# A change to a kernel

A Trainium2 kernel in raw Bass. Each change is traced through the code before it is run; then its result is given, and at the end why.

## The inputs

The reference program's inputs, by name, type and shape:

~~~text
L0_attn_a_x: float32 [1, 1024, 256]
L0_attn_a_norm_w: float32 [256]
L0_attn_a_wq: float32 [2048, 256]
L0_attn_a_wk: float32 [2048, 256]
L0_attn_a_wv: float32 [2048, 256]
L0_attn_a_wo: float32 [256, 2048]
L0_attn_a_qA: float32 [16, 256]
L0_attn_a_qB: float32 [2048, 16]
L0_attn_a_kA: float32 [16, 256]
L0_attn_a_kB: float32 [2048, 16]
L0_attn_a_vA: float32 [16, 256]
L0_attn_a_vB: float32 [2048, 16]
L0_attn_a_oA: float32 [16, 2048]
L0_attn_a_oB: float32 [256, 16]
L0_attn_b_Wq: float32 [256, 2048]
L0_attn_b_Wk: float32 [256, 512]
L0_attn_b_Wv: float32 [256, 512]
L0_attn_b_Wo: float32 [2048, 256]
L0_ffn_gate_w: float32 [16, 256]
L0_ffn_w_gate: float32 [16, 176, 256]
L0_ffn_w_up: float32 [16, 176, 256]
L0_ffn_w_down: float32 [16, 256, 176]
L0_ffn_sw_gate: float32 [352, 256]
L0_ffn_sw_up: float32 [352, 256]
L0_ffn_sw_down: float32 [256, 352]
~~~

## The kernel

This version passes the check below. Parts that the changes do not touch are left out, as marked.

~~~python
from contextlib import ExitStack
import numpy as np
import concourse.bass as bass
from concourse import mybir
F32 = mybir.dt.float32
F32R = mybir.dt.float32r
BF16 = mybir.dt.bfloat16
U32 = mybir.dt.uint32
ALU = mybir.AluOpType
ACT = mybir.ActivationFunctionType
AX = mybir.AxisListType
P = 128
T = 1024
NT = T // P
D = 256
NC = D // P
HALF = 512
LN_EPS = 1e-5
RMS_EPS = 1e-6
# ... lines 20 to 29 stand in the diff
DB = 64
CHB = 12
NE = 16
# ... lines 33 to 40 left out
WO_RING = 4
# ... lines 42 to 54 left out
def build(nc, d, out):
    ctx = ExitStack()
    with ctx:
        def sb(name, shape, dt=F32, c=ctx):
            return c.enter_context(nc.sbuf_tensor(name, shape, dt))
        sem = Sems(nc, ctx)
# ... lines 61 to 68 stand in the diff
        norm_w = sb("norm_w", [P, NC])
        stats = sb("stats", [P, NT, 6])
# ... lines 71 to 74 left out
        rope = sb("rope", [P, 2, T])
        ra = sb("ra", [P, 2, HALF])
        rb = sb("rb", [P, 2, HALF])
        own = ExitStack()
# ... lines 79 to 101 left out
            cinv = sb("cinv", [P, NT], c=own)
        ot = sb("ot", [P, 2, HA, HALF])
# ... lines 104 to 121 stand in the diff
            maska = sb("maska", [P, 2, KW], BF16, own)
# ... lines 123 to 131 stand in the diff
        own = ExitStack()
        with own:
            wb = sb("wb", [P, NC, 3 * P], c=own)
# ... lines 135 to 140 stand in the diff
            kh = sb("kh", [P, 2, 2, T], F32R, own)
            wvb_hi = qh[:, 1, 0, :].rearrange("p (c n) -> p c n", c=NC)
            wvb_lo = qh[:, 1, 1, :].rearrange("p (c n) -> p c n", c=NC)
# ... lines 144 to 165 left out
        def after(engine, name, n):
            if not isinstance(n, int) or n > 0:
                engine.wait_ge(sem(name), n)
# ... lines 169 to 187 left out
        def _(sp):
            for n in range(NT // 2):
                sp.dma_start(x[:, 2 * n:2 * n + 2, :],
                             d["x"][2 * n:2 * n + 2].rearrange("t p d -> p t d")).then_inc(sem(f"x_loaded{n}"), 16)
# ... lines 192 to 207 stand in the diff
            def out_proj(s, w, lora):
                if s == "a":
                    sp.wait_ge(sem("a_weff"), HA)
                else:
                    sp.wait_ge(sem("b_rot"), 6 * NG)
                if lora:
                    sp.dma_start(ob[:, :], d["ob"]).then_inc(sem(f"{s}_ob_loaded"), 16)
                for h in range(HA):
                    u = h % WO_RING
# ... lines 217 to 224 stand in the diff
                    if guard:
                        sp.wait_ge(sem(f"{s}_w_hi"), since(s, "w_hi") + j - 1)
                        sp.wait_ge(sem(f"{s}_w_lo"), since(s, "w_lo") + j - 1)
                    sp.dma_start(wf[:, u, :], d["wf"][j]).then_inc(sem(f"{s}_wf_loaded{u}"), 16)
                load(0, 0, False)
                sp.dma_start(wg[:, :, :], d["wg"]).then_inc(sem(f"{s}_consts"), 16)
                load(1, 1, False)
                sp.wait_ge(sem(f"{before}_oacc"), 2 * HA)
                sp.dma_start(iota[:, :, :], d["iota"]).then_inc(sem(f"{s}_iota"), 16)
# ... lines 234 to 239 left out
            sp.dma_start(wvb[:, :, :], d["wvb"]).then_inc(sem("b_wv_loaded"), 16)
            sp.dma_start(wb[:, :, :], d["wb"][0]).then_inc(sem("wb_loaded"), 16)
            sp.dma_start(rope[:, :, :], d["rope_b"]).then_inc(sem("b_consts"), 16)
            sp.dma_start(maskb[:, :], d["maskb"]).then_inc(sem("b_consts"), 16)
            def load_group(g):
                sp.wait_ge(sem("b_w_hi"), g)
                sp.wait_ge(sem("b_w_lo"), g)
                sp.dma_start(wb[:, :, :], d["wb"][g]).then_inc(sem("wb_loaded"), 16)
            def swap(n, r):
                sp.wait_ge(sem("b_raw"), n + 1)
                for src, dst in ((32, 0), (0, 32), (96, 64), (64, 96)):
                    sp.dma_start(rb[dst:dst + 32, r, :], raw[src:src + 32, r, :]).then_inc(
# ... lines 252 to 264 left out
            for n in range(NT // 2):
                sp.wait_ge(sem("g_added"), since("g", "added") + n + 1)
                sp.dma_start(out[2 * n:2 * n + 2].rearrange("t p d -> p t d"),
                             x[:, 2 * n:2 * n + 2, :]).then_inc(sem("stored"), 16)
            sp.wait_ge(sem("stored"), 16 * (NT // 2))
# ... lines 270 to 281 stand in the diff
                for t in range(4 * half, 4 * half + 4):
                    dve.wait_ge(me, since(s, "ln") + 4 * half + t + 1)
# ... lines 284 to 293 left out
            def normalized(s, half):
                dve.wait_ge(sem(f"{s}_rstd"), since(s, "rstd") + half + 1)
                for t in range(4 * half, 4 * half + 4):
                    v.tensor_scalar(z[:, t, :], x[:, t, :], mv[:, t, 0:1],
                                    rstd[:, 1 if s == "a" else 0, t:t + 1],
                                    ALU.subtract, ALU.mult).then_inc(sem(f"{s}_z"), 1)
# ... lines 300 to 305 left out
                for half in range(2):
                    normalized("a", half)
# ... lines 308 to 314 stand in the diff
                                                     scalar=norm_w[:, q % 2:q % 2 + 1], in1=hi,
                                                     op0=ALU.mult, op1=ALU.subtract)
# ... lines 317 to 319 left out
            def residual(s, half):
                if s in ("f", "g"):
                    dve.wait_ge(sem(f"{s}_down"), since(s, "down") + (HALF_0_DONE, 2 * NJ)[half])
                else:
                    dve.wait_ge(sem(f"{s}_oacc"), HA * (half + 1))
# ... lines 325 to 333 left out
            def add_norm(h):
                if h == 0:
                    dve.wait_ge(sem("a_zt"), 4)
                for t in (2 * h, 2 * h + 1):
                    v.tensor_scalar(z[:, t, :], x[:, t, :], mv[:, t, 0:1], rstd[:, 0, t:t + 1],
                                    ALU.subtract, ALU.mult).then_inc(sem("a_zz"), 1)
# ... lines 340 to 342 left out
            def rope_piece(bank, r, half, swaps):
                at = slice(HALF * half, HALF * half + HALF)
                v.tensor_tensor(ra[:, r, :], ps[:, bank, :], rope[:, 0, at], ALU.mult)
                for src, dst, n in swaps:
                    last = v.tensor_tensor(rb[dst:dst + n, r, :], ps[src:src + n, bank, :],
                                           rope[src:src + n, 1, at], ALU.mult)
                return last
            first_norm()
# ... lines 351 to 363 stand in the diff
                last.then_inc(sem("a_weff"), 1)
            def rope_a(h, piece):
# ... lines 366 to 369 left out
            def row_max(h, u, n):
                dve.wait_ge(sem("a_scores"), 4 * h + n + 1)
                after(dve, "a_exp", 4 * h + n - 3)
                bank = 2 + (n + 2 * u) % 4
                v.tensor_reduce(nmax[:, 2 * n:2 * n + 2], ps[:, bank, 0:2 * KW].rearrange("p (t k) -> p t k", t=2),
                                AX.X, ALU.max, negate=True).then_inc(sem("a_max"), 1)
            def row_inv(h, n):
                dve.wait_ge(sem("a_exp"), 4 * h + n + 1)
# ... lines 378 to 386 stand in the diff
                    elif kind == "max":
                        row_max(h, (u + dh) % 2, n)
                    elif kind == "inv":
# ... lines 390 to 401 stand in the diff
                                       in1=wo[:, h % WO_RING, :], op0=ALU.mult,
                                       op1=ALU.add).then_inc(sem("a_woe"), 1)
            def out_weight_lo(s, h):
                dve.wait_ge(sem(f"{s}_wo_hi"), h + 1)
                v.tensor_tensor(wos[:, h, 1, :], woe[:, h % 2, :] if s == "a" else wo[:, h % WO_RING, :],
                                wos[:, h, 0, :].bitcast(F32), ALU.subtract).then_inc(sem(f"{s}_wo_lo"), 1)
            def out_lo(s, half, h):
                n = HA * half + h
                dve.wait_ge(sem(f"{s}_ot_hi"), n + 1)
                v.tensor_tensor(ot_lo[:, n % OT_RING, :], ot[:, half, h, :], ot_hi[:, n % OT_RING, :].bitcast(F32),
                                ALU.subtract).then_inc(sem(f"{s}_ot_lo"), 1)
# ... lines 413 to 423 stand in the diff
                        residual(s, 0)
                    elif h == 3:
                        mean_square(nxt, s, 0)
# ... lines 427 to 430 left out
                    elif h == 9:
                        dve.wait_ge(sem(f"{nxt}_wg_hi"), since(nxt, "wg_hi") + 1)
                        v.tensor_tensor(wg_lo[:, :, :], wg[:, :, :], wg_hi[:, :, :].bitcast(F32),
                                        ALU.subtract).then_inc(sem(f"{nxt}_wg_lo"), 1)
                    elif h == 10:
# ... lines 436 to 443 stand in the diff
                                ALU.subtract).then_inc(sem(f"{s}_w_lo"), 1)
            out_proj("a", "f")
            def ffn(s, before):
# ... lines 447 to 453 left out
                def w_lo(j, slot, u):
                    ffn_weight_lo(s, j, slot, u)
# ... lines 456 to 460 left out
                def route_top(half):
# ... lines 462 to 466 left out
                    v.tensor_tensor(ex[:, four, :], lg[:, four, :], top[:, four, 0:1].broadcast_to([P, 4, NE]),
                                    ALU.subtract).then_inc(sem(f"{s}_shifted"), 1)
# ... lines 469 to 490 left out
                def step(k, half, b, routed, between=None):
                    dve.wait_ge(sem(f"{s}_silu"), since(s, "silu") + k + 1)
                    if routed:
                        v.tensor_tensor(sg[:, b, :], sg[:, b, :], cwu[:, HALF * half:HALF * half + HALF],
                                        ALU.mult).then_inc(sem(f"{s}_sgc"), 1)
                        dve.wait_ge(sem(f"{s}_sgc"), since(s, "sgc") + k + 1 - HEAD_STEPS)
                    dve.wait_ge(sem(f"{s}_u"), since(s, "u") + k + 1)
                    if not isinstance(k, int) or k >= 2:
                        dve.wait_ge(sem(f"{s}_h_hi"), since(s, "h_hi") + k - 1)
                    v.tensor_tensor(hf[:, b, :], ps[:, 2 + b, :], sg[:, b, :], ALU.mult).then_inc(sem(f"{s}_h"), 1)
                    if between is not None:
                        between()
                    dve.wait_ge(sem(f"{s}_h_hi"), since(s, "h_hi") + k + 1)
                    if not isinstance(k, int) or k >= 2:
                        dve.wait_ge(sem(f"{s}_down"), since(s, "down") + k - 1)
                    v.tensor_tensor(h_lo[:, b, :], hf[:, b, :], h_hi[:, b, :].bitcast(F32),
                                    ALU.subtract).then_inc(sem(f"{s}_h_lo"), 1)
# ... lines 508 to 513 left out
                step(0, 0, 0, False, lambda: logits_out(0))
                route_top(0)
# ... lines 516 to 522 stand in the diff
                route_top(1)
                step(4, 1, 0, False)
# ... lines 525 to 529 left out
                v.tensor_copy(cwu[:, HALF:T], ps[:, 2, :]).then_inc(sem(f"{s}_c_1"), 1)
# ... lines 531 to 594 left out
            def pt_lo_b(h, s):
                c = CHB * h + s
                first, n = chunk_columns(s)
# ... lines 598 to 650 left out
        def _(pool):
            g_ = nc.gpsimd
# ... lines 653 to 659 left out
            norm("a", 0)
# ... lines 661 to 669 stand in the diff
                if piece == 0:
                    after(pool, "a_scores", 4 * h - 4)
                at = HALF * (piece % 2)
                dst = qr[:, u, at:at + HALF] if piece < 2 else kr[:, u, PAD + at:PAD + at + HALF]
                g_.tensor_tensor(dst, ra[:, piece % 2, :], rb[:, piece % 2, :], ALU.add).then_inc(sem("a_rot"), 1)
# ... lines 675 to 681 stand in the diff
                for kind, dh, n in steps_a(("w_lo", "rotate", "norm"), i, u):
# ... lines 683 to 692 left out
            def w_lo_b(g):
                pool.wait_ge(sem("b_w_hi"), g + 1)
                after(pool, "b_proj", 6 * g)
                g_.tensor_tensor(wb_lo[:, :, :], wb[:, :, :], wb_hi[:, :, :].bitcast(F32),
                                 ALU.subtract).then_inc(sem("b_w_lo"), 1)
            def rot_b(n, piece, r=None):
                half = piece % 2
                r = half if r is None else r
                pool.wait_ge(sem(f"b_swapped{r}"), 64 * (n // 2 + 1) if isinstance(n, int) else 32 * n + 64 - 32 * half)
# ... lines 702 to 745 left out
        def _(act):
# ... lines 747 to 753 stand in the diff
                                            scale=norm_w[:, q % 2:q % 2 + 1])
                    else:
                        ins = s_.copy(xt_hi[:, q % 2, at], ps[:, bank + q % 2, :])
                    ins.then_inc(sem(f"{s}_xt_hi"), 1)
# ... lines 758 to 775 stand in the diff
                after(act, "a_inv", 4 * h + n - 3)
# ... lines 777 to 791 stand in the diff
                n = HA * half + h
                act.wait_ge(sem(f"{s}_ot"), OT_READY[s] * (h + 1))
                after(act, f"{s}_oacc", n - OT_RING + 1)
                s_.copy(ot_hi[:, n % OT_RING, :], ot[:, half, h, :]).then_inc(sem(f"{s}_ot_hi"), 1)
            def out_weight_hi(s, h):
                if s == "a":
                    act.wait_ge(sem("a_woe"), h + 1)
                    s_.copy(wos[:, h, 0, :], woe[:, h % 2, :]).then_inc(sem("a_wo_hi"), 1)
                else:
# ... lines 801 to 824 stand in the diff
                out_hi(s, 1, 1)
                for h in range(HA):
                    if h + 2 < HA:
                        out_hi(s, 1, h + 2)
                    if h == 6:
                        act.wait_ge(sem(f"{nxt}_consts"), since(nxt, "consts") + 16)
                        s_.copy(wg_hi[:, :, :], wg[:, :, :]).then_inc(sem(f"{nxt}_wg_hi"), 1)
                    elif h == 7:
                        ffn_weight_hi(nxt, 0, 0, 0)
                    elif h == 11:
# ... lines 835 to 840 stand in the diff
                    act.wait_ge(sem(f"{s}_down"), since(s, "down") + 2 * j - 5)
                elif j >= RING:
                    act.wait_ge(sem(f"{s}_down"), since(s, "down") + LAST_STEP[j - RING] + 1)
                s_.copy(wf_hi[:, slot, :], wf[:, u, :]).then_inc(sem(f"{s}_w_hi"), 1)
            out_proj("a", "f")
            def w_hi_b(g):
                act.wait_ge(sem("wb_loaded"), 16 * (g + 1))
                after(act, "b_proj", 6 * g)
                s_.copy(wb_hi[:, :, :], wb[:, :, :]).then_inc(sem("b_w_hi"), 1)
            def ffn(s, before):
# ... lines 851 to 854 left out
                def w_hi(j, slot, u):
                    return lambda: ffn_weight_hi(s, j, slot, u)
                def step(k, b, between=None):
                    act.wait_ge(sem(f"{s}_g"), since(s, "g") + k + 1)
                    if not isinstance(k, int) or k >= 2:
                        act.wait_ge(sem(f"{s}_h"), since(s, "h") + k - 1)
                    s_.activation(sg[:, b, :], ps[:, b, :], ACT.Silu).then_inc(sem(f"{s}_silu"), 1)
                    if between is not None:
                        between()
                    act.wait_ge(sem(f"{s}_h"), since(s, "h") + k + 1)
                    if not isinstance(k, int) or k >= 2:
                        act.wait_ge(sem(f"{s}_down"), since(s, "down") + k - 1)
                    s_.copy(h_hi[:, b, :], hf[:, b, :]).then_inc(sem(f"{s}_h_hi"), 1)
# ... lines 868 to 874 stand in the diff
                act.wait_ge(sem(f"{s}_shifted"), since(s, "shifted") + 2)
                s_.activation(ex[:, :, :], ex[:, :, :], ACT.Exp).then_inc(sem(f"{s}_ex"), 1)
# ... lines 877 to 879 left out
                s_.copy(cwu[:, 0:HALF], ps[:, 0, :]).then_inc(sem(f"{s}_c_0"), 1)
# ... lines 881 to 885 left out
                for k, j, half in TAIL:
                    n = SPLIT_IN_TAIL.get(k)
                    step(k, k % 2, None if n is None else w_hi(n, n % RING, n % 2))
                    if s == "f":
                        if k == HALF_0_DONE - 2:
                            act.wait_ge(sem("b_wv_loaded"), 16)
                            s_.copy(wvb_hi[:, :, :], wvb[:, :, :]).then_inc(sem("b_wv_hi"), 1)
# ... lines 893 to 925 left out
            def pt_hi_b(h, s):
                c = CHB * h + s
                first, n = chunk_columns(s)
# ... lines 929 to 937 left out
                for kind, dh, i in steps(("exp", "pt_hi", "o_low", "raw", "high"), g, hh):
# ... lines 939 to 997 left out
        def _(pe):
            t_ = nc.tensor
            def mm(o, l, r, start=True, stop=True):
                return t_.matmul(o, l, r, start=start, stop=stop)
            def norm(s, half, bank):
                for q in range(2 * half, 2 * half + 2):
                    for m in range(4):
                        t = 4 * (q // 2) + m
                        pe.wait_ge(sem(f"{s}_z"), since(s, "z") + t + 1)
                        last = t_.transpose(ps[:, bank + q % 2, P * m:P * m + P], z[:, t, P * (q % 2):P * (q % 2) + P],
                                            idf[:, :])
                    last.then_inc(sem(f"{s}_zt"), 1)
            def three(o, lhs, rhs, first=True, last=True):
                terms = [(lhs(c, a), rhs(c, b)) for c in range(NC) for a, b in ((0, 0), (0, 1), (1, 0))]
                for n, (l, r) in enumerate(terms):
# ... lines 1013 to 1032 stand in the diff
                    pe.wait_ge(sem("a_w_lo"), h + 1)
                if piece >= 2:
                    pe.wait_ge(sem("a_mul"), 4 * h + piece - 1)
# ... lines 1036 to 1042 stand in the diff
                      lambda c, a: (wqk_hi, wqk_lo)[a][:, u, c, w, :],
                      lambda c, b: xt(b, c, at, HALF)).then_inc(sem("a_qk"), 1)
            def values(i, piece):
                if piece == 0:
                    pe.wait_ge(sem("a_w_lo"), 2 * i + 2)
# ... lines 1048 to 1058 stand in the diff
                if n == 0:
                    pe.wait_ge(sem("a_rot"), 4 * h + 4)
# ... lines 1061 to 1064 left out
                bank = 2 + (n + 2 * u) % 4
                for m in range(2):
# ... lines 1067 to 1069 left out
                    last = mm(o, idb[:, :], maska[:, 0 if t == 0 else 1, :], False, True)
                last.then_inc(sem("a_scores"), 1)
# ... lines 1072 to 1099 stand in the diff
                    h = 2 * i + u + dh
                    if kind == "lora":
# ... lines 1102 to 1115 left out
            def out_proj(s, nxt):
                def step(half, h):
                    n = HA * half + h
                    if half == 0:
                        pe.wait_ge(sem(f"{s}_wo_lo"), h + 1)
                    pe.wait_ge(sem(f"{s}_ot_lo"), n + 1)
                    for m in range(4):
                        o = ps[:, ACC[s][half] + m // 2, D * (m % 2):D * (m % 2) + D]
                        for k, (a, w) in enumerate(((0, 0), (0, 1), (1, 0))):
                            ins = t_.matmul(o, (ot_hi, ot_lo)[a][:, n % OT_RING, P * m:P * m + P], wos[:, h, w, :],
                                            start=h == 0 and k == 0 and m % 2 == 0, stop=h == HA - 1 and k == 2,
# ... lines 1127 to 1135 stand in the diff
                    step(1, h)
# ... lines 1137 to 1139 left out
            def ffn(s, before):
                def logits_low(half):
                    pe.wait_ge(sem(f"{s}_xt_lo"), since(s, "xt_lo") + 2 * half + 2)
                    if half == 0:
                        pe.wait_ge(sem(f"{s}_wg_lo"), since(s, "wg_lo") + 1)
                    three(ps[0:NE, ACC[s][half], :], lambda c, a: (wg_hi, wg_lo)[a][:, c, :],
                          lambda c, b: xt(b, c, HALF * half, HALF)).then_inc(sem(f"{s}_logits_t"), 1)
                def logits_turned(half):
                    pe.wait_ge(sem(f"{s}_lgs"), since(s, "lgs") + half + 1)
                    for t in range(4 * half, 4 * half + 4):
                        last = t_.transpose(ps[:, ACC[s][half] + 1, NE * (t % 4):NE * (t % 4) + NE],
                                            lgs[:, P * t:P * t + P], idf[0:NE, 0:NE])
                    last.then_inc(sem(f"{s}_logits"), 1)
                def up(k, j, slot, half, b):
                    pe.wait_ge(sem(f"{s}_w_lo"), since(s, "w_lo") + j + 1)
# ... lines 1155 to 1157 left out
                    three(ps[:, b, :], lambda c, a: (wf_hi, wf_lo)[a][:, slot, P * c:P * c + P],
                          lambda c, p: xt(p, c, at, HALF)).then_inc(sem(f"{s}_g"), 1)
# ... lines 1160 to 1163 left out
                def down(k, slot, half, b, first=False, last=False):
                    pe.wait_ge(sem(f"{s}_h_lo"), since(s, "h_lo") + k + 1)
                    for m in range(4):
                        o = ps[:, ACC[s][half] + m // 2, D * (m % 2):D * (m % 2) + D]
                        for n, (a, w) in enumerate(((0, 0), (0, 1), (1, 0))):
                            ins = t_.matmul(o, (h_hi, h_lo)[a][:, b, P * m:P * m + P],
                                            (wf_hi, wf_lo)[w][:, slot, 2 * D:3 * D],
                                            start=first and n == 0 and m % 2 == 0, stop=last and n == 2,
                                            skip_group_check=True)
# ... lines 1173 to 1188 left out
                for t in range(NT):
                    last = t_.transpose(ps[:, 2 * (t // 4), P * (t % 4):P * (t % 4) + P],
# ... lines 1191 to 1238 left out
            def scores(h, g, kp, hh, i):
# ... lines 1240 to 1244 left out
                bank = 2 * (i % 2)
# ... lines 1246 to 1253 left out
            def turn(h, par, s):
# ... lines 1255 to 1260 left out
                first, n = chunk_columns(s)
                base = 4 if s < 8 else 0
                for m in range(first, first + n):
                    last = t_.transpose(ps[:, 4 + s % 2, P * m:P * m + P],
                                        pb(par, base + m)[:, P * block:P * block + P], idf[:, :])
                last.then_inc(sem("b_turned"), 1)
            def products(h, g, gp, hh, s):
                c = CHB * h + s
                first, n = chunk_columns(s)
                bank = 6 if s < 8 else 7
# ... lines 1271 to 1344 left out
    for kind in kinds:
        piece = kind in PIECES
# ... lines 1347 to 1358 left out
DUE_A = {
    "scores": [-2814, -2697, 374, 3456],
    "max": [-5526, -2751, -703, 2846],
    "exp": [-3466, -584, -433, 2074],
    "inv": [-3918, -2077, 933, 3313],
    "norm": [-1286, 252, 5740, 8099],
    "turn": [3024, 3161, 3794, 7608],
    "pt": [1207, 1472, 2634, 7879],
    "products": [3717, 5961, 10934, 11408],
    "qk": [-11595, -10158, -8812, -6881],
    "rope": [-12107, -11071, -10381, -8168],
    "rotate": [-10532, -8716, -2282, -2146],
    "o_out": [6909, 10401],
    "lora": [-23336],
# ... lines 1373 to 1380 stand in the diff
    found = []
    for kind in kinds:
        for n, due in enumerate(DUE_A[kind]):
            if kind in PAIRED:
                behind, at = divmod(due - 10000 * u, 20000)
                if at >= 10000:
                    continue
                exists = not isinstance(i, int) or 0 <= i - behind < HA // 2
            else:
                behind, at = divmod(due, 10000)
                exists = not isinstance(i, int) or 0 <= 2 * i + u - behind < HA
# ... lines 1392 to 1397 stand in the diff
def pieces_before(g, hh):
    done = sum(due < 10000 * hh + DUE["products"][8] for due in DUE["proj"])
    return 6 * g + 6 + (0 if isinstance(g, int) and g == NG - 1 else done)
def chunk_columns(slot):
    first = max(0, slot - 4) if slot < 8 else slot - 8
# ... lines 1403 to 1406 left out
ACC = {"a": (6, 4), "f": (6, 4), "b": (4, 6), "g": (4, 6)}
# ... lines 1408 to 1427 left out
def loads(n, u, each):
    return (each // 2) * n + each - (each // 2) * u
def rope_table(half, copies, scale, by_source):
    inv = (1.0 / 10000.0 ** (np.arange(half, dtype=np.float32) / half)).astype(np.float32)
# ... lines 1432 to 1437 left out
def kernel(**inputs):
# ... lines 1439 to 1446 left out
    m["idf"] = np.eye(P, dtype=f)
    m["idb"] = np.eye(P, dtype=f).astype(bf16)
# ... lines 1449 to 1462 stand in the diff
    seen = (k > q) & (k <= q + WIN)
# ... lines 1464 to 1491 left out
~~~

## The check

Each version is built for the chip and then run in the instruction-level simulator with its race detector on. The run must end, and the outputs must be finite and agree with the reference within bounds. A version can fail by a data race, a semaphore race, a deadlock, NaN or inf, wrong values, a read of memory that it has not written, or a refusal by the build. The simulator fills memory that was never written with NaN and refuses most reads of bytes that still belong to an earlier tile.

## Change 1, to the kernel above

~~~diff
--- before.py
+++ after.py
@@ -20,10 +20,11 @@
 HA = 16
 WIN = 64
 PAD = WIN
-TP = PAD + T + PAD
-NV = TP // P
 KW = WIN + P
 RANK = 16
+LR = 3 * RANK
+LO = 64
+OR = 80
 LORA_SCALE = 1.0 / RANK
 NG = 8
 QPG = 4
@@ -61,8 +62,8 @@
         ps = ctx.enter_context(nc.psum_tensor("ps", [P, 8, HALF], F32))
         x = sb("x_res", [P, NT, D])
         z = sb("z", [P, NT, D])
-        xt_hi = sb("xt_hi", [P, NC, TP], F32R)
-        xt_lo = sb("xt_lo", [P, NC, TP], F32R)
+        xt_hi = sb("xt_hi", [P, NC, T], F32R)
+        xt_lo = sb("xt_lo", [P, NC, T], F32R)
         yt = sb("yt", [P, 2 * NC, HALF])
         idf = sb("idf", [P, P])
         idb = sb("idb", [P, P], BF16)
@@ -104,18 +105,21 @@
         own = ExitStack()
         with own:
             wa = sb("wa", [P, 2, NC, 3, P], c=own)
-            lb = sb("lb", [3 * RANK, 2, 3 * P], c=own)
-            la = sb("la", [3 * RANK, NC, P], c=own)
-            wef = sb("wef", [P, 2, NC, 3, P], c=own)
+            lb = sb("lb", [P, 2, 3 * P], c=own)
+            lb_hi = sb("lb_hi", [P, 2, 3 * P], F32R, own)
+            lb_lo = sb("lb_lo", [P, 2, 3 * P], F32R, own)
+            la = sb("la", [P, NC, P], c=own)
+            las = sb("las", [P, NC, P], F32R, own)
+            wef = sb("wef", [P, NC, 3, P], c=own)
             wqk_hi = sb("wqk_hi", [P, 2, NC, 2, P], F32R, own)
             wqk_lo = sb("wqk_lo", [P, 2, NC, 2, P], F32R, own)
             wv_hi = sb("wv_hi", [P, NC, 2, P], F32R, own)
             wv_lo = sb("wv_lo", [P, NC, 2, P], F32R, own)
             qr = sb("qr", [P, 2, T], c=own)
             kr = sb("kr", [P, 2, PAD + T], c=own)
-            va = sb("va", [P, 2, NV, 2, P], c=own)
+            va = sb("va", [P, 2, NT, 2, P], c=own)
             pa = sb("pa", [P, NT, 2 * P], c=own)
-            pta = sb("pta", [P, 2, HALF], c=own)
+            pta = sb("pta", [P, 2, NT * KW], c=own)
             nmax = sb("nmax", [P, NT], c=own)
             rsum = sb("rsum", [P, NT], c=own)
             rinv = sb("rinv", [P, NT], c=own)
@@ -123,9 +127,10 @@
         own = ExitStack()
         with own:
             wo = sb("wo", [P, WO_RING, D], c=own)
-            oa = sb("oa", [RANK, WO_RING, P], c=own)
-            ob = sb("ob", [RANK, D], c=own)
+            ob = sb("ob", [OR, D], c=own)
+            ob_s = sb("ob_s", [OR, D], F32R, own)
             woe = sb("woe", [P, 2, D], c=own)
+            oa_s = sb("oa_s", [OR, HA, P], F32R, own)
             ot_hi = sb("ot_hi", [P, OT_RING, HALF], F32R, own)
             ot_lo = sb("ot_lo", [P, OT_RING, HALF], F32R, own)
             wos = sb("wos", [P, HA, 2, D], F32R, own)
@@ -135,6 +140,7 @@
             wb_hi = sb("wb_hi", [P, NC, 3 * P], F32R, own)
             wb_lo = sb("wb_lo", [P, NC, 3 * P], F32R, own)
             wvb = yt[:, 0:NC, :]
+            oa = yt[0:OR, :, :].rearrange("p a n -> p (a n)").rearrange("p (h d) -> p h d", h=HA)
             vb = ot[:, 0, :, :].rearrange("p (g k) (t d) -> p g k t d", k=2, d=DB)[:, :, 1, :, :]
             raw = sb("raw", [P, 2, HALF], c=own)
             qh = sb("qh", [P, 2, 2, T], F32R, own)
@@ -192,16 +198,17 @@
             sp.dma_start(idf[:, :], d["idf"]).then_inc(sem("ident_loaded"), 16)
             sp.dma_start(idb[:, :], d["idb"]).then_inc(sem("ident_loaded"), 16)
             sp.dma_start(norm_w[:, :], d["norm_w"]).then_inc(sem("ident_loaded"), 16)
-            sp.dma_start(la[:, :, :], d["la"]).then_inc(sem("a_consts"), 16)
+            sp.dma_start(la[:, :, :], d["la"]).then_inc(sem("a_la_loaded"), 16)
             sp.dma_start(maska[:, :, :], d["maska"]).then_inc(sem("a_consts"), 16)
             sp.dma_start(rope[:, :, :], d["rope_a"]).then_inc(sem("a_consts"), 16)
             def load_head(h, u, guard):
                 if guard:
                     sp.wait_ge(sem("a_weff"), h - 1)
+                sp.dma_start(lb[:, u, :], d["lb"][h]).then_inc(sem(f"lb_loaded{u}"), 16)
                 sp.dma_start(wa[:, u, :, :, :], d["wa"][h]).then_inc(sem(f"wa_loaded{u}"), 16)
-                sp.dma_start(lb[:, u, :], d["lb"][h]).then_inc(sem(f"wa_loaded{u}"), 16)
             load_head(0, 0, False)
             load_head(1, 1, False)
+            sp.dma_start(oa, d["oa"]).then_inc(sem("oa_loaded"), 16)
             with sp.Fori(1, HA // 2) as i:
                 for u in range(2):
                     load_head(2 * i + u, u, True)
@@ -217,8 +224,6 @@
                     if h >= WO_RING:
                         sp.wait_ge(sem(f"{s}_woe" if lora else f"{s}_wo_lo"), h - WO_RING + 1)
                     sp.dma_start(wo[:, u, :], d[w][h]).then_inc(sem(f"{s}_wo_loaded{u}"), 16)
-                    if lora:
-                        sp.dma_start(oa[:, u, :], d["oa"][h]).then_inc(sem(f"{s}_wo_loaded{u}"), 16)
             def ffn(s, before):
                 sp.wait_ge(sem(f"{before}_oacc"), HA)
                 def load(j, u, guard):
@@ -270,12 +275,8 @@
         @block.vector
         def _(dve):
             v = nc.vector
-            v.memset(xt_hi[:, :, 0:PAD].bitcast(F32), 0.0)
-            v.memset(xt_hi[:, :, PAD + T:TP].bitcast(F32), 0.0)
-            v.memset(xt_lo[:, :, 0:PAD].bitcast(F32), 0.0)
-            v.memset(xt_lo[:, :, PAD + T:TP].bitcast(F32), 0.0)
             v.memset(kr[:, :, 0:PAD], 0.0)
-            v.memset(pa[:, :, KW:2 * P], 0.0)
+            v.memset(pa[:, :, 0:WIN], 0.0)
             v.memset(negh[:, :, :], -0.5).then_inc(sem("padded"), 1)
             def variance(s, half):
                 me = sem(f"{s}_ln")
@@ -308,7 +309,7 @@
             def norm_lo(s, half, bank):
                 for q in range(2 * half, 2 * half + 2):
                     dve.wait_ge(sem(f"{s}_xt_hi"), since(s, "xt_hi") + q + 1)
-                    at = slice(PAD + HALF * (q // 2), PAD + HALF * (q // 2) + HALF)
+                    at = slice(HALF * (q // 2), HALF * (q // 2) + HALF)
                     hi = xt_hi[:, q % 2, at].bitcast(F32)
                     if s == "a":
                         ins = v.scalar_tensor_tensor(out=xt_lo[:, q % 2, at], in0=ps[:, bank + q % 2, :],
@@ -351,13 +352,17 @@
             dve.wait_ge(sem("ident_loaded"), 48)
             norm_lo("a", 0, 0)
             norm_lo("a", 1, 2)
+            def low_rank_lo(h, u):
+                dve.wait_ge(sem("a_lb_hi"), h + 1)
+                v.tensor_tensor(lb_lo[0:LO, u, :], lb[0:LO, u, :], lb_hi[0:LO, u, :].bitcast(F32),
+                                ALU.subtract).then_inc(sem("a_lb_lo"), 1)
             def weff(h, u):
                 dve.wait_ge(sem("a_lora"), h + 1)
-                dve.wait_ge(sem(f"wa_loaded{u}"), loads(h, u, 32))
-                after(dve, "a_w_hi", h - 1)
-                after(dve, "a_w_lo", h - 1)
+                dve.wait_ge(sem(f"wa_loaded{u}"), loads(h, u, 16))
+                after(dve, "a_w_hi", h)
+                after(dve, "a_w_lo", h)
                 for c in range(NC):
-                    last = v.scalar_tensor_tensor(out=wef[:, u, c, :, :].rearrange("p m d -> p (m d)"),
+                    last = v.scalar_tensor_tensor(out=wef[:, c, :, :].rearrange("p m d -> p (m d)"),
                                                   in0=ps[:, c, 0:3 * P], scalar=LORA_SCALE,
                                                   in1=wa[:, u, c, :, :].rearrange("p m d -> p (m d)"),
                                                   op0=ALU.mult, op1=ALU.add)
@@ -378,9 +383,17 @@
                 after(dve, "a_pn", 4 * h + n - 3)
                 v.reciprocal(rinv[:, 2 * n:2 * n + 2], rsum[:, 2 * n:2 * n + 2]).then_inc(sem("a_inv"), 1)
             def head_a(i, ip, u):
-                for kind, dh, n in steps_a(("weff", "rope", "max", "inv"), i, u):
+                if isinstance(i, int) and 2 * i + u == HA - 1:
+                    dve.wait_ge(sem("a_oa_hi"), 1)
+                    v.tensor_tensor(oa_s[LO:OR, :, :], oa[LO:OR, :, :], oa_s[LO:OR, :, :].bitcast(F32),
+                                    ALU.subtract).then_inc(sem("a_oa_lo"), 1)
+                    v.tensor_tensor(ob_s[32:LO, :], ob[32:LO, :], ob_s[32:LO, :].bitcast(F32),
+                                    ALU.subtract).then_inc(sem("a_oa_lo"), 1)
+                for kind, dh, n in steps_a(("lb_lo", "weff", "rope", "max", "inv"), i, u):
                     h = 2 * i + u + dh
-                    if kind == "weff":
+                    if kind == "lb_lo":
+                        low_rank_lo(h, (u + dh) % 2)
+                    elif kind == "weff":
                         weff(h, (u + dh) % 2)
                     elif kind == "rope":
                         rope_a(h, n)
@@ -390,12 +403,15 @@
                         row_inv(h, n)
                 if isinstance(i, int) and 0 <= 2 * i + u < 4:
                     add_norm(2 * i + u)
-            dve.wait_ge(sem("a_consts"), 48)
+            dve.wait_ge(sem("a_la_hi"), 1)
+            v.tensor_tensor(las[LO:P, :, :], la[LO:P, :, :], las[LO:P, :, :].bitcast(F32),
+                            ALU.subtract).then_inc(sem("a_la_lo"), 1)
+            dve.wait_ge(sem("a_consts"), 32)
             all_pairs(dve, head_a)
             dve.wait_ge(sem("a_xz"), NT)
             def low_rank_added(h):
                 dve.wait_ge(sem("a_ol"), h + 1)
-                dve.wait_ge(sem(f"a_wo_loaded{h % WO_RING}"), 32 * (h // WO_RING + 1))
+                dve.wait_ge(sem(f"a_wo_loaded{h % WO_RING}"), 16 * (h // WO_RING + 1))
                 after(dve, "a_wo_hi", h - 1)
                 after(dve, "a_wo_lo", h - 1)
                 v.scalar_tensor_tensor(out=woe[:, h % 2, :], in0=ps[:, h % 2, 0:D], scalar=LORA_SCALE,
@@ -413,11 +429,12 @@
             def out_proj(s, nxt):
                 if s == "a":
                     low_rank_added(0)
+                    low_rank_added(1)
                 for h in range(HA):
-                    if s == "a" and h + 1 < HA:
-                        low_rank_added(h + 1)
                     out_weight_lo(s, h)
                     out_lo(s, 0, h)
+                    if s == "a" and h + 2 < HA:
+                        low_rank_added(h + 2)
                 for h in range(HA):
                     out_lo(s, 1, h)
                     if h == 1:
@@ -436,8 +453,10 @@
                         ffn_weight_lo(nxt, 0, 0, 0)
                     elif h == 12:
                         norm_lo(nxt, 0, 0)
-                    elif h == 14:
+                    elif h == 13:
                         ffn_weight_lo(nxt, 1, 1, 1)
+                    elif h == 15:
+                        ffn_weight_lo(nxt, 2, 2, 0)
             def ffn_weight_lo(s, j, slot, u):
                 dve.wait_ge(sem(f"{s}_w_hi"), since(s, "w_hi") + j + 1)
                 v.tensor_tensor(wf_lo[:, slot, :], wf[:, u, :], wf_hi[:, slot, :].bitcast(F32),
@@ -516,7 +535,6 @@
                 norm_lo(s, 1, ACC[before][1])
                 step(1, 0, 1, False)
                 route_chosen(0)
-                w_lo(2, 2, 0)
                 step(2, 0, 0, False)
                 w_lo(3, 3, 1)
                 step(3, 1, 1, False, lambda: logits_out(1))
@@ -661,9 +679,9 @@
             norm("a", 1)
             def w_lo(h, u):
                 pool.wait_ge(sem("a_w_hi"), h + 1)
-                g_.tensor_tensor(wqk_lo[:, u, :, :, :], wef[:, u, :, 0:2, :], wqk_hi[:, u, :, :, :].bitcast(F32),
+                g_.tensor_tensor(wqk_lo[:, u, :, :, :], wef[:, :, 0:2, :], wqk_hi[:, u, :, :, :].bitcast(F32),
                                  ALU.subtract)
-                g_.tensor_tensor(wv_lo[:, :, u, :], wef[:, u, :, 2, :], wv_hi[:, :, u, :].bitcast(F32),
+                g_.tensor_tensor(wv_lo[:, :, u, :], wef[:, :, 2, :], wv_hi[:, :, u, :].bitcast(F32),
                                  ALU.subtract).then_inc(sem("a_w_lo"), 1)
             def rot(h, u, piece):
                 pool.wait_ge(sem("a_mul"), 4 * h + piece + 1)
@@ -675,7 +693,7 @@
             def p_norm(h, n):
                 pool.wait_ge(sem("a_inv"), 4 * h + n + 1)
                 two = slice(2 * n, 2 * n + 2)
-                g_.tensor_tensor(pa[:, two, 0:KW], pa[:, two, 0:KW],
+                g_.tensor_tensor(pa[:, two, WIN:2 * P], pa[:, two, WIN:2 * P],
                                  rinv[:, two].unsqueeze(2).broadcast_to([P, 2, KW]),
                                  ALU.mult).then_inc(sem("a_pn"), 1)
             def head_a(i, ip, u):
@@ -747,7 +765,7 @@
             s_ = nc.scalar
             def norm(s, half, bank):
                 for q in range(2 * half, 2 * half + 2):
-                    at = slice(PAD + HALF * (q // 2), PAD + HALF * (q // 2) + HALF)
+                    at = slice(HALF * (q // 2), HALF * (q // 2) + HALF)
                     act.wait_ge(sem(f"{s}_zt"), since(s, "zt") + q + 1)
                     if s == "a":
                         ins = s_.activation(xt_hi[:, q % 2, at], ps[:, bank + q % 2, :], ACT.Copy,
@@ -758,18 +776,23 @@
             act.wait_ge(sem("ident_loaded"), 48)
             norm("a", 0, 0)
             norm("a", 1, 2)
+            act.wait_ge(sem("a_la_loaded"), 16)
+            s_.copy(las[:, :, :], la[:, :, :]).then_inc(sem("a_la_hi"), 1)
+            def low_rank_hi(h, u):
+                act.wait_ge(sem(f"lb_loaded{u}"), loads(h, u, 16))
+                after(act, "a_lora", h - 1)
+                s_.copy(lb_hi[:, u, :], lb[:, u, :]).then_inc(sem("a_lb_hi"), 1)
             def w_hi(h, i, u):
                 act.wait_ge(sem("a_weff"), h + 1)
                 after(act, "a_qk", 4 * h - 4)
-                after(act, "a_v", 5 * i)
-                s_.copy(wqk_hi[:, u, :, :, :], wef[:, u, :, 0:2, :])
-                s_.copy(wv_hi[:, :, u, :], wef[:, u, :, 2, :]).then_inc(sem("a_w_hi"), 1)
+                after(act, "a_v", 4 * i)
+                s_.copy(wqk_hi[:, u, :, :, :], wef[:, :, 0:2, :])
+                s_.copy(wv_hi[:, :, u, :], wef[:, :, 2, :]).then_inc(sem("a_w_hi"), 1)
             def v_out(i, ip, piece):
-                act.wait_ge(sem("a_v"), 5 * i + piece + 1)
+                act.wait_ge(sem("a_v"), 4 * i + piece + 1)
                 after(act, "a_pv", 8 * i - 8)
-                n = 2 if piece < 4 else 1
-                s_.copy(va[:, ip, 2 * piece:2 * piece + n, :, :].rearrange("p t u d -> p (t u d)"),
-                        ps[:, piece % 2, 0:n * 2 * P]).then_inc(sem("a_vout"), 1)
+                s_.copy(va[:, ip, 2 * piece:2 * piece + 2, :, :].rearrange("p t u d -> p (t u d)"),
+                        ps[:, piece % 2, :]).then_inc(sem("a_vout"), 1)
             def exps(h, u, n):
                 act.wait_ge(sem("a_max"), 4 * h + n + 1)
                 after(act, "a_turned", 4 * h + n - 3)
@@ -777,15 +800,16 @@
                 bank = 2 + (n + 2 * u) % 4
                 for m in range(2):
                     t = 2 * n + m
-                    last = s_.activation(pa[:, t, 0:KW], ps[:, bank, KW * m:KW * m + KW], ACT.Exp,
+                    last = s_.activation(pa[:, t, WIN:2 * P], ps[:, bank, KW * m:KW * m + KW], ACT.Exp,
                                          bias=nmax[:, t:t + 1], accum_out=rsum[:, t:t + 1])
                 last.then_inc(sem("a_exp"), 1)
-            def pt_out(h, n):
+            def pt_out(h, u, n):
                 act.wait_ge(sem("a_turned"), 4 * h + n + 1)
-                after(act, "a_pv", 4 * h + n - 1)
-                s_.copy(pta[:, n % 2, :], ps[:, 6 + n % 2, :]).then_inc(sem("a_pt"), 1)
+                after(act, "a_pv", 4 * h - 4)
+                first, w = chunk_a(n)
+                s_.copy(pta[:, u, first:first + w], ps[:, 6 + n % 2, 0:w]).then_inc(sem("a_pt"), 1)
             def o_out(h, u, half):
-                act.wait_ge(sem("a_pv"), 4 * h + 2 * half + 2)
+                act.wait_ge(sem("a_pv"), 4 * h + half + 3)
                 s_.copy(ot[:, half, h, :],
                         ps[:, 2 + 2 * u + half, :]).then_inc(sem("a_ot"), 1)
             def out_hi(s, half, h):
@@ -801,24 +825,38 @@
                     act.wait_ge(sem(f"b_wo_loaded{h % WO_RING}"), 16 * (h // WO_RING + 1))
                     s_.copy(wos[:, h, 0, :], wo[:, h % WO_RING, :]).then_inc(sem("b_wo_hi"), 1)
             def head_a(i, ip, u):
-                for kind, dh, n in steps_a(("w_hi", "v_out", "exp", "pt", "o_out"), i, u):
+                if isinstance(i, int) and 2 * i + u == HA:
+                    for h in range(2):
+                        out_hi("a", 0, h)
+                        out_weight_hi("a", h)
+                if isinstance(i, int) and 2 * i + u == HA - 1:
+                    act.wait_ge(sem("oa_loaded"), 16)
+                    act.wait_ge(sem("a_ob_loaded"), 16)
+                    act.wait_ge(sem("a_lora"), HA)
+                    s_.copy(ob_s[:, :], ob[:, :])
+                    s_.copy(oa_s[:, :, :], oa).then_inc(sem("a_oa_hi"), 1)
+                for kind, dh, n in steps_a(("lb_hi", "w_hi", "v_out", "exp", "pt", "o_out"), i, u):
                     h = 2 * i + u + dh
-                    if kind == "w_hi":
+                    if kind == "lb_hi":
+                        low_rank_hi(h, (u + dh) % 2)
+                    elif kind == "w_hi":
                         w_hi(h, i + (u + dh) // 2, (u + dh) % 2)
                     elif kind == "v_out":
                         v_out(i + dh, (ip + dh) % 2, n)
                     elif kind == "exp":
                         exps(h, (u + dh) % 2, n)
                     elif kind == "pt":
-                        pt_out(h, n)
+                        pt_out(h, (u + dh) % 2, n)
                     elif kind == "o_out":
                         o_out(h, (u + dh) % 2, n)
             all_pairs(act, head_a)
             def out_proj(s, nxt):
-                out_hi(s, 0, 0)
-                out_hi(s, 0, 1)
+                if s == "b":
+                    out_hi(s, 0, 0)
+                    out_hi(s, 0, 1)
                 for h in range(HA):
-                    out_weight_hi(s, h)
+                    if s == "b" or h > 1:
+                        out_weight_hi(s, h)
                     if h + 2 < HA:
                         out_hi(s, 0, h + 2)
                 out_hi(s, 1, 0)
@@ -835,6 +873,8 @@
                         norm(nxt, 0, 0)
                     elif h == 12:
                         ffn_weight_hi(nxt, 1, 1, 1)
+                    elif h == 14:
+                        ffn_weight_hi(nxt, 2, 2, 0)
             def ffn_weight_hi(s, j, slot, u):
                 act.wait_ge(sem(f"{s}_wf_loaded{u}"), since(s, f"wf_loaded{u}") + loads(j, u, 16))
                 if not isinstance(j, int):
@@ -868,7 +908,6 @@
                 logits_low(0)
                 step(0, 0)
                 step(1, 1, lambda: norm(s, 1, ACC[before][1]))
-                ffn_weight_hi(s, 2, 2, 0)
                 step(2, 0, w_hi(3, 3, 1))
                 logits_low(1)
                 step(3, 1)
@@ -1013,20 +1052,23 @@
                     ins = mm(o, l, r, start=first and n == 0, stop=last and n == len(terms) - 1)
                 return ins
             def xt(part, c, a, n):
-                return (xt_hi, xt_lo)[part][:, c, PAD + a:PAD + a + n]
+                return (xt_hi, xt_lo)[part][:, c, a:a + n]
             pe.wait_ge(sem("ident_loaded"), 48)
             norm("a", 0, 0)
             norm("a", 1, 2)
-            pe.wait_ge(sem("a_consts"), 48)
+            pe.wait_ge(sem("a_consts"), 32)
             def lora(h, i, u):
-                pe.wait_ge(sem(f"wa_loaded{u}"), loads(h, u, 32))
+                pe.wait_ge(sem("a_lb_lo"), h + 1)
+                if isinstance(h, int) and h == 0:
+                    pe.wait_ge(sem("a_la_lo"), 1)
                 after(pe, "a_mul", 4 * h - 4)
                 if u == 0:
-                    after(pe, "a_vout", 5 * i)
+                    after(pe, "a_vout", 4 * i)
                 elif isinstance(h, int) and h == 1:
                     pe.wait_ge(sem("a_weff"), 1)
                 for c in range(NC):
-                    last = mm(ps[:, c, 0:3 * P], la[:, c, :], lb[:, u, :])
+                    mm(ps[:, c, 0:3 * P], las[:, c, :], lb_hi[:, u, :], True, False)
+                    last = mm(ps[:, c, 0:3 * P], las[0:LO, c, :], lb_lo[0:LO, u, :], False, True)
                 last.then_inc(sem("a_lora"), 1)
             def qk(h, u, piece):
                 if piece == 0:
@@ -1036,7 +1078,7 @@
                 elif not (isinstance(h, int) and h == HA - 1):
                     pe.wait_ge(sem("a_weff"), h + 2)
                 else:
-                    pe.wait_ge(sem("a_vout"), 5 * (HA // 2))
+                    pe.wait_ge(sem("a_vout"), 4 * (HA // 2))
                 w = piece // 2
                 at = HALF * (piece % 2)
                 three(ps[:, piece % 2, :],
@@ -1048,11 +1090,11 @@
                 if piece < 2:
                     pe.wait_ge(sem("a_mul"), 8 * i + 3 + piece)
                 else:
-                    pe.wait_ge(sem("a_vout"), 5 * i + piece - 1)
-                for m in range(2 if piece < 4 else 1):
+                    pe.wait_ge(sem("a_vout"), 4 * i + piece - 1)
+                for m in range(2):
                     t = 2 * piece + m
                     last = three(ps[:, piece % 2, 2 * P * m:2 * P * m + 2 * P],
-                                 lambda c, a: xt(a, c, P * t - PAD, P),
+                                 lambda c, a: xt(a, c, P * t, P),
                                  lambda c, b: (wv_hi, wv_lo)[b][:, c, :, :].rearrange("p u d -> p (u d)"))
                 last.then_inc(sem("a_v"), 1)
             def scores_a(h, u, n):
@@ -1072,28 +1114,34 @@
             def turn_a(h, n):
                 pe.wait_ge(sem("a_pn"), 4 * h + n + 1)
                 after(pe, "a_pt", 4 * h + n - 1)
-                for m in range(4):
-                    last = t_.transpose(ps[:, 6 + n % 2, P * m:P * m + P],
-                                        pa[:, 2 * n + m // 2, P * (m % 2):P * (m % 2) + P], idf[:, :])
+                at = 0
+                for t in (2 * n, 2 * n + 1):
+                    if t > 0:
+                        t_.transpose(ps[:, 6 + n % 2, at:at + WIN], pa[0:WIN, t, 0:P], idf[0:WIN, 0:WIN])
+                        at += WIN
+                    last = t_.transpose(ps[:, 6 + n % 2, at:at + P], pa[:, t, P:2 * P], idf[:, :])
+                    at += P
                 last.then_inc(sem("a_turned"), 1)
             def products_a(h, i, ip, u, n):
                 pe.wait_ge(sem("a_pt"), 4 * h + n + 1)
-                pe.wait_ge(sem("a_vout"), 5 * i + n + 2)
-                for m in range(2):
-                    t = 2 * n + m
-                    o = ps[:, 2 + 2 * u + t // 4, P * (t % 4):P * (t % 4) + P]
-                    for b in range(2):
-                        last = mm(o, va[:, ip, t + b, u, :], pta[:, n % 2, P * (2 * m + b):P * (2 * m + b) + P],
-                                  b == 0, b == 1)
+                pe.wait_ge(sem("a_vout"), 4 * i + n + 1)
+                for b in range(max(0, 2 * n - 1), 2 * n + 1 if n < 3 else NT):
+                    q, end = P * b, min(P * b + KW, T)
+                    while q < end:
+                        w = min(end, HALF * (q // HALF) + HALF) - q
+                        last = t_.matmul(ps[:, 2 + 2 * u + q // HALF, q % HALF:q % HALF + w], va[:, ip, b, u, :],
+                                         pta[:, u, KW * b + q - P * b:KW * b + q - P * b + w],
+                                         start=b == 0 or q == HALF, stop=True, skip_group_check=True)
+                        q += w
                 last.then_inc(sem("a_pv"), 1)
             def low_rank_a(h):
-                pe.wait_ge(sem(f"a_wo_loaded{h % WO_RING}"), 32 * (h // WO_RING + 1))
                 after(pe, "a_woe", h - 1)
-                mm(ps[:, h % 2, 0:D], oa[:, h % WO_RING, :], ob[:, :]).then_inc(sem("a_ol"), 1)
+                mm(ps[:, h % 2, 0:D], oa_s[:, h, :], ob_s[:, :]).then_inc(sem("a_ol"), 1)
             def head_a(i, ip, u):
-                if isinstance(i, int) and 2 * i + u == HA:
+                if isinstance(i, int) and 2 * i + u == HA - 1:
                     pe.wait_ge(sem("a_mul"), 4 * HA)
-                    pe.wait_ge(sem("a_ob_loaded"), 16)
+                    pe.wait_ge(sem("a_vout"), 4 * (HA // 2))
+                    pe.wait_ge(sem("a_oa_lo"), 2)
                     low_rank_a(0)
                     low_rank_a(1)
                 for kind, dh, n in steps_a(("lora", "qk", "values", "scores", "turn", "products"), i, u):
@@ -1127,9 +1175,9 @@
                                             skip_group_check=True)
                     ins.then_inc(sem(f"{s}_oacc"), 1)
                 for h in range(HA):
-                    step(0, h)
                     if s == "a" and h + 2 < HA:
                         low_rank_a(h + 2)
+                    step(0, h)
                 for h in range(HA):
                     if h == 0:
                         pe.wait_ge(sem(f"{s}_ot"), OT_ALL[s])
@@ -1373,8 +1421,10 @@
     "weff": [-26505],
     "w_hi": [-22148],
     "w_lo": [-20996],
-    "values": [-5947, -5197, -5193, -4867, -4660],
-    "v_out": [-6442, -5984, -5916, -4629, -3917],
+    "lb_hi": [-29900],
+    "lb_lo": [-29800],
+    "values": [-5947, -5197, -4867, -4660],
+    "v_out": [-6442, -5984, -4629, -3917],
 }
 PAIRED = ("values", "v_out")
 def steps_a(kinds, i, u):
@@ -1392,6 +1442,9 @@
             if exists:
                 found.append((at, kind, -behind, n))
     return [step[1:] for step in sorted(found)]
+def chunk_a(n):
+    first = max(0, 2 * n * KW - WIN)
+    return first, 2 * n * KW + KW + P - first
 def head_at(g, gp, hh, dh):
     dg, hh = divmod(hh + dh, QPG)
     return g + dg, (gp + dg) % 2, hh
@@ -1449,14 +1502,19 @@
     m["norm_w"] = a["attn_a_norm_w"].reshape(NC, P).T
     w = np.stack([a["attn_a_wq"], a["attn_a_wk"], a["attn_a_wv"]]).reshape(3, HA, P, NC, P)
     m["wa"] = w.transpose(1, 4, 3, 0, 2)
-    m["la"] = np.concatenate([a["attn_a_qA"], a["attn_a_kA"], a["attn_a_vA"]]).reshape(3 * RANK, NC, P)
+    la = np.concatenate([a["attn_a_qA"], a["attn_a_kA"], a["attn_a_vA"]]).reshape(LR, NC, P)
+    m["la"] = np.zeros((P, NC, P), f)
+    m["la"][0:LR] = m["la"][LO:LO + LR] = la
     lb = np.zeros((HA, 3, RANK, 3, P), f)
     for n, key in enumerate(("qB", "kB", "vB")):
         lb[:, n, :, n, :] = a[f"attn_a_{key}"].reshape(HA, P, RANK).transpose(0, 2, 1)
-    m["lb"] = lb.reshape(HA, 3 * RANK, 3 * P)
+    m["lb"] = np.zeros((HA, P, 3 * P), f)
+    m["lb"][:, 0:LR] = m["lb"][:, LO:LO + LR] = lb.reshape(HA, LR, 3 * P)
     m["wo_a"] = a["attn_a_wo"].T.reshape(HA, P, D)
-    m["oa"] = a["attn_a_oA"].reshape(RANK, HA, P).transpose(1, 0, 2)
-    m["ob"] = a["attn_a_oB"].T
+    m["oa"], m["ob"] = np.zeros((OR, HA, P), f), np.zeros((OR, D), f)
+    for row in (0, 32, LO):
+        m["oa"][row:row + RANK] = a["attn_a_oA"].reshape(RANK, HA, P)
+        m["ob"][row:row + RANK] = a["attn_a_oB"].T
     m["rope_a"] = rope_table(64, 1, 128.0 ** -0.25, True)
     m["rope_b"] = rope_table(32, 2, 64.0 ** -0.25, False)
     q, k = np.arange(P)[:, None], np.arange(KW)[None, :]
~~~

### Trace

1. Hunks in the diff's order.
 - Constants: TP and NV go; LR=48, LO=64, OR=80 arrive.
 - `xt_hi`/`xt_lo` lose their pads. `lb`, `la` grow to 128 rows. `lb_hi`, `lb_lo`, `las`, `ob_s`, `oa_s` are new, `wef` is single, `va` has 8 tiles, `pta` is [P,2,1536], and `oa` is a view of `yt`.
 - SP: `a_la_loaded`, `lb_loaded{u}`, `oa_loaded` split off; `a_consts` totals 32.
 - DVE: memsets, `low_rank_lo`, `weff`, `las`/`oa_s`/`ob_s` subtractions, and the `out_proj` and FFN order.
 - Pool: `w_lo` and `p_norm` indices.
 - ACT: `low_rank_hi`, `v_out` (4 pieces), `pt_out`, `o_out` waits, `out_proj` order.
 - PE: `lora` in two products, `values`, `turn_a` by key chunks, `products_a` by key tile, `low_rank_a`.
 - Tables: `lb_hi`, `lb_lo`, `values`, `v_out`, `chunk_a`; host layouts.

2. Low rank. Do the stacked rows give the three products? `las` gets a copy of all of `la`, then rows 64–127 become `la - las`. `lb_hi` holds the high part in both row groups. Product one gives hi·hi + lo·hi, and `las[0:LO]` × `lb_lo[0:LO]` gives hi·lo. The host fills rows 0–47 and 64–111 and zeros the rest, so no row is unwritten. PE waits `a_la_lo` at h=0 and `a_lb_lo` at every h. This closes.

3. `oa_s`/`ob_s`: rows 0, 32 and 64 give hi·hi, hi·lo (`ob_s[32:LO]` subtracted), and lo·hi (`oa_s[LO:OR]` subtracted). `low_rank_a` follows `pe.wait_ge(sem("a_oa_lo"), 2)`. This closes.

4. Does the second scope reuse first-scope bytes too early? If scopes start at the same address: `wo` 0–4096, `ob` –5120, `ob_s` –6144, `woe` –8192, `oa_s` –16384. First scope: `wa` 0–6144, `lb` –9216, `lb_hi` –12288, `lb_lo` –15360, `la` –16384. ACT writes `oa_s` after `act.wait_ge(sem("a_lora"), HA)`, which covers the last reads of `lb_hi` and `lb_lo`; `ob` arrives after `a_weff` 16, covering `wa`. That overlay closes.

5. Single `wef`: `weff(h)` waits `a_w_hi` h and `a_w_lo` h, so both readers of head h-1 are done. In slot g, `w_hi(g+3)` is at 7852 (-22148 = -3·10000 + 7852), and `weff(g+3)` at 3495 needs `w_hi(g+2)` from slot g-1. No cycle here.

6. Probability chunks. `chunk_a`: n=0 gives first 0, width 320; n=1 gives first 320, width 384; n=2 704; n=3 1088, ending at 1472. Key tile b begins at 192b: its own query tile's 128 columns, then 64 from tile b+1. `turn_a` for t=2 first writes 64 columns of t=2 against keys of tile 1, at 192+128=320. The layout agrees. `pt_out(h)` waits `a_pv` 4h-4, so head h-2, the last user of the same `pta[:, u]`, is done.

7. `products_a`, head 0 (u=0), by hand. n=0: b=0, columns 0–192 of bank 2, start. n=1: b=1, 2, columns 128–320 and 256–448. n=2: b=3, columns 384–512 of bank 2, then columns 0–64 of bank 3; then b=4, columns 0–192 of bank 3. n=3: b=5, 6, 7.
 Bank 2 is therefore finished only by n=2, and `act.wait_ge(sem("a_pv"), 4 * h + half + 3)` agrees: half 0 of head 0 waits for `a_pv` 3.

8. Is `start` right in bank 3? `start=b==0 or q==HALF`: for b=3 the second piece has q=512, so start is true; for b=4, q starts at 128·4=512, so start is true again. The Trainium skill's PSUM page says that a first-flag matmul clears the bits and overwrites. The b=4 write covers columns 0–192, so the b=3 contribution in columns 0–64 is lost. Queries 512–574 attend keys in tile 3 (`k <= q + WIN` with a 64-key window), so their attention output is wrong if the run gets that far.

9. Does the later finish of bank 2 fit PE's program order? `steps_a` sorts by `at` within a slot. `"scores": [-2814, -2697, 374, 3456]` puts scores(1, n=2) in slot 1 at 374. `"products": [3717, 5961, 10934, 11408]` puts products(0, n=2) in slot 1 (behind 1) at 934. The diff changes neither row, so PE issues scores(1,2) before products(0,2).
 The bank of scores(1,2) is `bank = 2 + (n + 2 * u) % 4` = 2 + (2+2)%4 = 2, which is the bank still collecting half 0 of head 0.

10. Was that harmless before? Previously products n=1 finished tiles 2 and 3, so bank 2 was complete at 5961 in slot 0, and `o_out(0,0)` waited for `a_pv` 2. ACT could empty the bank before scores(1,2), and products n=2 touched bank 3 only. Now `o_out(0,0)` needs `a_pv` 3, which comes from products(0,2), behind scores(1,2) on PE.

11. What holds scores(1,2)? Lines 1061–1064 are left out. The version that passes must have ordered that write of bank 2 after ACT's read of bank 2 in `o_out(0,0)`, directly or through a chain, or it would have raced and destroyed head 0's sums. No changed line removes such an order. With it the cycle is: PE scores(1,2) waits for `o_out(0,0)`; ACT `o_out(0,0)` waits for `a_pv` 3; `a_pv` 3 comes from a later PE instruction. PE's matmuls are issued in program order, so nothing passes the wait. If the order came from elsewhere than a direct wait in those lines, it still ends at `o_out(0,0)` and the cycle stands.

12. Head 1 against head 2 repeats it: products(1,2) needs bank 4, and scores(2,2) uses 2+(2+0)%4=4 first.

13. Remaining places. `va` waits: products n=1 reads tiles up to 2 after `4 * i + n + 1` = 2 pieces (tiles 0–3), n=2 up to tile 4 after 3 pieces; enough. `v_out` fills 512 columns per piece. `ffn_weight_*(2,2,0)` moves to `out_proj` on both ACT and DVE, in the same order on each.

14. Weighing. Two faults stand: the cycle through bank 2, met in the first pair of heads on every schedule, and the double start in bank 3, which would give wrong values if the run went on. The cycle is met first: PE stops before scores(1,2), and ACT stops in `o_out(0,0)`. The forecast is a deadlock, with wrong values the alternative should the unseen guard not wait.

Verdict before the run: it deadlocks (chance of passing: 3 in 100).

### Result

The version deadlocked.

~~~text
DeadlockException: Deadlock detected!
simulate(): machine quiescent with 20 timeline(s) still parked — deadlock:
  Core 0: ACT waits for PE, PE waits for ACT.
  The program has branches, so an instruction said to be still to come may never run.
  Core 0: ACT is stuck at I-6735 (TensorCopy, kernel.py:813): a_pv (Sem233) is 2 and must be >= 3. PE I-11297 (Matmult, kernel.py:1132) would add 1, but comes 7 instructions after I-11289, where PE is stuck; 45 more instructions would add to it.
  Core 0: PE is stuck at I-11289 (Matmult, kernel.py:1040): a_ot (Sem234) is 0 and must be >= 1. ACT I-6735 (TensorCopy, kernel.py:813) would add 1, but ACT is stuck at it; 23 more instructions would add to it.
  Core 0: DVE is stuck at I-660 (E
~~~

## Trying a fix

Steps 9 to 11: PE at `a_ot` 0 before 1 is scores(1,2); ACT at `a_pv` 2 before 3 is `o_out(0,0)`. Products(0,2) must precede it. Step 8's second start needs mending, and so does slot 15, where PE awaits `a_oa_lo` before scores(15,2), blocking DVE's row_max(15,2).

~~~diff
--- before.py
+++ after.py
@@ -1132,5 +1132,5 @@
                         last = t_.matmul(ps[:, 2 + 2 * u + q // HALF, q % HALF:q % HALF + w], va[:, ip, b, u, :],
                                          pta[:, u, KW * b + q - P * b:KW * b + q - P * b + w],
-                                         start=b == 0 or q == HALF, stop=True, skip_group_check=True)
+                                         start=b == 0 or P * b < HALF == q, stop=True, skip_group_check=True)
                         q += w
                 last.then_inc(sem("a_pv"), 1)
@@ -1139,5 +1139,5 @@
                 mm(ps[:, h % 2, 0:D], oa_s[:, h, :], ob_s[:, :]).then_inc(sem("a_ol"), 1)
             def head_a(i, ip, u):
-                if isinstance(i, int) and 2 * i + u == HA - 1:
+                if isinstance(i, int) and 2 * i + u == HA:
                     pe.wait_ge(sem("a_mul"), 4 * HA)
                     pe.wait_ge(sem("a_vout"), 4 * (HA // 2))
@@ -1413,5 +1413,5 @@
     "turn": [3024, 3161, 3794, 7608],
     "pt": [1207, 1472, 2634, 7879],
-    "products": [3717, 5961, 10934, 11408],
+    "products": [3717, 5961, 10300, 11408],
     "qk": [-11595, -10158, -8812, -6881],
     "rope": [-12107, -11071, -10381, -8168],
~~~

Products(h,2) at 300 now precedes scores(h+1,2) at 374, so `a_pv` reaches 3 without `a_ot`. Only key tile 3 opens the second bank; tile 4 accumulates. With the low-rank products in slot 16, PE issues scores(15,2) first, and ACT and DVE reach `oa_s`. The remaining risk lies in the overlaid scopes and the left-out lines, where a race or another cycle could still be hidden; the printed waits suggest neither. Chance of passing: 77 in 100.

The patched version passed the check.

The run confirms that the patched version, not run on a chip, passes with the three edits together; no edit was tested alone. The table edit cures the cycle and the `start` edit the lost sums in the second bank. The third edit rests on slots 14, 15 and 16 being issued in that order by the left-out `all_pairs`. It gives up part of the change: `low_rank_a(0)` and `low_rank_a(1)` return from slot 15 to the top of slot 16.

## Why change 1 failed

A wait is a deadlock when another engine can meet it only after a later instruction of the waiting queue; this comes from code and message. In the passing kernel products(0, 1) finished the bank in slot 0, and `o_out(0, 0)` needed no product of slot 1. A chip would hang too: the Trainium skill's PSUM page has matmuls start in program order.

The same rule decides slot 15, provided that the left-out `all_pairs` issues the slots in order. DVE subtracts into `oa_s` only at the top of its slot 15, after max(15, 2), which -703 puts at 9297 of slot 14. That maximum needs scores(15, 2), which PE issues at 374 of slot 15, after the steps' preamble. A wait for `a_oa_lo` in that preamble closes a cycle. Before the change the preamble stood at `2 * i + u == HA` and waited for no such count.

For sums the rule is the one step 8 takes from the PSUM page: a product with `start` clears the bank's written-bits in the 32-partition quadrants it writes and overwrites its own columns, so it must not follow a product of a sum in that bank and those quadrants that is still open. Before the change each tile's columns had their own pair, `b == 0, b == 1`, finished before the next tile began.

The trace in hindsight. Steps 7, 9 and 10 decided it: the first bank is complete only at the third product step, and 374 precedes 934 in slot 1.

Step 11 inferred the guard from left-out lines; the message settles it, with PE waiting for `a_ot`. Step 4's overlay rested on an assumed common start address, which the results do not settle.

Step 8's second fault was never run by itself. In the patched version `P * b < HALF == q` is true for b=3 (384 < 512) and false for b=4 (512 < 512).

Step 3 checked the low-rank sums and the wait before them, but no step asked whether PE's wait at the top of slot 15 could be met. That fault was found from the code in the try; no run showed it. With it, step 14's count of two faults is one short.

To carry over. When products are regrouped so that a PSUM bank is finished by a later step, recheck the static issue table: that step must come on PE before the next write of the bank which waits for its evacuation. Where a contribution crosses into a second bank, count which product there carries `start`. When a wait moves to an earlier slot, check that no engine needs a later instruction of that queue to reach the increment.
